# A change to a kernel

A Trainium2 kernel in raw Bass. Each change is traced through the code before it is run; then its result is given, and at the end why.

## The inputs

From the reference program:

~~~python
kernel_name = 'mk_adaln_d1_jaxref_r4_f7cf9a'
~~~

The reference program's inputs, by name, type and shape:

~~~text
L0_attn_x: float32 [4, 1024, 512]
L0_attn_ln1_g: float32 [512]
L0_attn_ln1_b: float32 [512]
L0_attn_ln2_g: float32 [512]
L0_attn_ln2_b: float32 [512]
L0_attn_tm_w: float32 [512]
L0_attn_tm_u: float32 [512]
L0_attn_tm_mu_r: float32 [512]
L0_attn_tm_mu_k: float32 [512]
L0_attn_tm_mu_v: float32 [512]
L0_attn_tm_Wr: float32 [512, 512]
L0_attn_tm_Wk: float32 [512, 512]
L0_attn_tm_Wv: float32 [512, 512]
L0_attn_tm_Wout: float32 [512, 512]
L0_attn_cm_mu_r: float32 [512]
L0_attn_cm_mu_k: float32 [512]
L0_attn_cm_Wr: float32 [512, 512]
L0_attn_cm_Wk: float32 [512, 512]
L0_attn_cm_Wv: float32 [512, 512]
L0_ffn_Wr: float32 [8, 512]
L0_ffn_Wg: float32 [8, 352, 512]
L0_ffn_Wu: float32 [8, 352, 512]
L0_ffn_Wd: float32 [8, 512, 352]
L0_ffn_Wsg: float32 [704, 512]
L0_ffn_Wsu: float32 [704, 512]
L0_ffn_Wsd: float32 [512, 704]
L0_c: float32 [4, 512]
L0_wmod: float32 [512, 3072]
~~~

## The kernel

This version passes the check below. Parts that the changes do not touch are left out, as marked.

~~~python
import math
from contextlib import ExitStack
import concourse.bass as bass
from concourse import mybir
ALU = mybir.AluOpType
ACT = mybir.ActivationFunctionType
AX = mybir.AxisListType
F32 = mybir.dt.float32
F32R = mybir.dt.float32r
I32 = mybir.dt.int32
P = 128
D = 512
C = D // P
B, T = 4, 1024
N = B * T
NT = N // P
TPB = T // P
EPS = 1e-5
E = 8
F = 352
FK = -(-F // P)
# ... lines 22 to 29 left out
SPLIT = 19
LAG = 4
# ... lines 32 to 40 left out
LN_1E8 = 18.420680743952367
# ... lines 42 to 46 left out
        self.sem = sem
        self.at = {name: i + 1 for i, name in enumerate(names)}
# ... lines 49 to 56 left out
    def __init__(self, pair, offset, count, first=0):
        self.pair, self.offset, self.count, self.first = pair, offset, count, first
# ... lines 59 to 67 left out
    def only(self, n):
        return self.pair is None and self.n == n
# ... lines 70 to 77 left out
ROUTED0 = 2 * SPLIT
# ... lines 79 to 150 left out
class Shelf:
    def __init__(self, nc, at):
        self.nc, self.at = nc, at
    def put(self, name, shape, dt=F32):
# ... lines 155 to 162 stand in the diff
    with eng.Fori(0, (high - low) // 2) as k:
        for j in range(2):
            body(Tile(k, low + j, NT))
    for t in range(high, JOIN):
        body(Tile(None, t, NT))
# ... lines 168 to 189 left out
def in_turn(*stages):
    def body(t):
        for stage_of, lag in stages:
            s = t.back(lag)
            if s.real():
                stage_of(s)
    lags = [lag for _, lag in stages]
    return max(0, -min(lags)), max(0, max(lags)), body
# ... lines 198 to 207 left out
        for stage_of, lag in stages:
# ... lines 209 to 212 left out
def build(nc, io, out):
    x_d = io["x"].rearrange("b t d -> (b t) d")
    out_d = out.rearrange("b t d -> (b t) d")
    def scratch(name, shape, dt=F32):
        return nc.dram_tensor(name, shape, dt).ap()
    mod_d = scratch("mod_rows", [B, 6 * D])
# ... lines 219 to 221 left out
    h3_d = scratch("h3_rows", [N, D])
# ... lines 223 to 226 left out
    with ctx:
        def sem(name):
            return ctx.enter_context(nc.semaphore(name))
# ... lines 230 to 233 left out
        def flat(ap):
            return ap.rearrange("p a b -> p (a b)")
        psum = [ctx.enter_context(nc.psum_tensor(f"bank{i}", [P, D], F32)) for i in range(8)]
# ... lines 237 to 254 left out
        vecs = consts.put("vecs", [P, 9, C])
# ... lines 256 to 259 left out
        G1, B1, G2, B2, MUR, MUK, MUV, MUR2, MUK2 = range(9)
        logits = consts.put("logits", [P, NT, 8])
        wrt = consts.put("wrt", [P, C, 8])
        wrt_hl = consts.put("wrt_hl", [P, C, 16], F32R)
        wrt_hi, wrt_lo = wrt_hl[:, :, 0:8], wrt_hl[:, :, 8:16]
# ... lines 265 to 280 stand in the diff
        mod1 = first.put("mod1", [P, B, 2, D])
        h_t = first.put("h_t", [P, 2, D])
        hh = first.put("hh", [P, 2, D])
# ... lines 284 to 290 stand in the diff
        z_t = stage[1][:, 0:D]
        sk_t = stage[1][:, D:2 * D]
        vk_t = stage[1][:, 2 * D:3 * D]
        rw_t = stage[1][:, 3 * D:4 * D]
# ... lines 295 to 300 stand in the diff
        zero_rows = first.put("zero_rows", [P, D])
# ... lines 302 to 305 left out
        mv1h = first.put("mv1h", [P, 2, 2])
# ... lines 307 to 315 stand in the diff
        for i in range(2):
            gu_hi.append(second.put(f"gu{i}_hi", [P, C, GU], F32R))
            gu_in.append(Shelf(nc, second.at).put(f"gu{i}_in", [P, C, GU]))
            gu_lo.append(second.put(f"gu{i}_lo", [P, C, GU], F32R))
# ... lines 320 to 332 left out
        second.at = max(second.at, w1_at + 8 * 4 * C * D + 4 * (2 * D + D + 8 * D))
# ... lines 334 to 345 left out
        sc_rows = second.put("sc_rows", [P, 2, D])
# ... lines 347 to 390 left out
        base = fourth.put("base", [P, NT, D])
# ... lines 392 to 402 left out
        steps_below = temp.put("steps_below", [P, NJ, E])
# ... lines 404 to 411 stand in the diff
        cb_out = raw[1][:, 0:4 * D].rearrange(by_pair, s=2, a=2)
        vec_in = sem("vec_in")
# ... lines 414 to 420 stand in the diff
        gb_in = sem("gb_in")
        x_in = pair_of_sems("x_in")
# ... lines 423 to 443 left out
        sc_out = pair_of_sems("sc_out")
        sc_last_in = pair_of_sems("sc_last_in")
        sc_last_out = sem("sc_last_out")
# ... lines 447 to 453 left out
        const_pool = sem("const_pool")
# ... lines 455 to 460 stand in the diff
        wsplit_lo = sem("wsplit_lo")
        lnx_vec = steps("lnx_vec", "stats", "moments")
        lnx_pool = steps("lnx_pool", "var", "rstd")
        lnh_vec = steps("lnh_vec", "scaled", "h", "stats", "moments")
# ... lines 465 to 512 left out
        route_vec = sem("route_vec")
# ... lines 514 to 530 left out
        SHARED_SPLITS = [("gu", 0), ("dn", 0), ("gu", 1), ("dn", 1)]
        SHARED_HI_STEP, SHARED_LO_STEP = [0, 2, 3, 4], [0, 3, 4, 5]
        def shared_split(part, i):
            return sh_split_lo, SHARED_SPLITS.index((part, i)) + 1
        def shared_halves(part, i):
            if part == "gu":
                return flat(gu_in[i][:]), flat(gu_hi[i][:]), flat(gu_lo[i][:])
# ... lines 538 to 546 stand in the diff
                pe.matmul(acc, act_hi[i], w_hi[i], start=(i == 0), stop=False)
                pe.matmul(acc, act_hi[i], w_lo[i], start=False, stop=False)
                last = pe.matmul(acc, act_lo[i], w_hi[i], start=False, stop=(i == chunks - 1))
            return last
        def chunks_of(ap, n=C):
            return [ap[:, c, :] for c in range(n)]
        def turn(pe, bank, rows):
            for c in range(C):
                last = pe.transpose(bank[:, c * P:(c + 1) * P], rows[:, c * P:(c + 1) * P], ident[:])
# ... lines 556 to 566 left out
        PS_LG = psum[3][:, F:F + 16]
        PS_RANK = psum[3][:, F + 16:F + 16 + (GT + 1) * E].rearrange("p (t e) -> p t e", e=E)
        def mod_t_ready(t):
            batch = t.n // TPB
            return mod_t_in[batch % 2], 16 * (batch // 2) + 16
# ... lines 572 to 580 stand in the diff
        PAD_ROWS_AT = len(GROUPS) * ROUTE_OPS + 3
        SHIFTS_AT = PAD_ROWS_AT + 35
# ... lines 583 to 593 left out
        def wait_a2(eng):
            eng.wait_ge(*lg_vec.done(NT - 1, "copied"))
            for p in range(2):
                eng.wait_ge(xres_out[p], 16 * (NT // 2))
                eng.wait_ge(h3_out[p], 16 * (NT // 2))
        def wait_routed(eng):
            for p in range(2):
                eng.wait_ge(ys_out[p], 16 * len(range(p, NU, 2)))
        PS_X, PS_G, PS_U, PS_H, PS_RT, PS_Y = psum[0], psum[1:3], psum[3:5], psum[5], psum[6], psum[7]
# ... lines 603 to 649 stand in the diff
                row = sp.snap(t.n * P) if t.pair is not None else t.n * P
                if t.back(2).real():
                    sp.wait_ge(*lnh_vec.done(t.back(2).n, "scaled"))
                sp.dma_start(x_t[:, t.p, :], x_d[bass.ds(row, P), :]).then_inc(x_in[t.p], 16)
# ... lines 654 to 662 left out
            def load_hin(t):
# ... lines 664 to 678 left out
            def first_x2(t):
# ... lines 680 to 683 left out
            def load_shared_gu(i):
                sp.dma_start(flat(gu_in[i][:]), io["sh_gu"][i]).then_inc(sw_in[i], 16)
            def shared_gate_up(t):
                if t.only(NT) or t.only(NT + 1):
# ... lines 688 to 694 stand in the diff
                sp.dma_start(dn_in[i][:, 0:whole, :],
                             io["sh_dn"][i][0:whole * P, :].rearrange("(k p) d -> p k d", p=P)).then_inc(sw_in[2 + i], 16)
                sp.dma_start(dn_in[i][0:F - whole * P, whole, :],
                             io["sh_dn"][i][whole * P:F, :]).then_inc(sw_in[2 + i], 16)
            def load_gb(batch):
                sp.dma_start(gb_t[:], mod_d[batch, 5 * D:6 * D].partition_broadcast(P)).then_inc(gb_in, 16)
# ... lines 701 to 752 left out
                sp.wait_ge(*base_vec.done(tile, "base"))
                sp.dma_start(xres_d[row:row + P, :], rs_t[:]).then_inc(rs_out, 16)
            def load_scattered(n):
                if n == 0:
                    sp.wait_ge(route_ones, 2)
                    sp.wait_ge(route_const, 4)
                if n >= 2:
                    sp.wait_ge(sc_out[n % 2], 32 * (n // 2))
                sp.wait_ge(h3_out[n % 2], 16 * (n // 2) + 16)
                sp.dma_start(sc_rows[:, n % 2, :], h3_d[n * P:(n + 1) * P, :]).then_inc(sc_in[n % 2], 16)
# ... lines 763 to 765 left out
            lead, _, channel_step = in_turn((load_mod, 0), (load_x2r, 0), (load_xr, 0), (load_shared, 0), (load_rs, LAG),
# ... lines 767 to 773 left out
            def time_step_and_gate_up(t):
                time_step(t)
# ... lines 776 to 782 stand in the diff
            for b in EARLY_BATCHES:
# ... lines 784 to 790 left out
            def load_gu(j):
                if j >= 2:
                    sp.wait_ge(*rw_lo_vec.done(j - 2, "gu_lo"))
                if j >= NJ:
                    load_raw_gu(sp, j % 2, io["sh_gu"][j - NJ])
                    return
                column = table_column(j)
                expert_of[j] = sp.value_load(eid[0:1, column:column + 1], min_val=0, max_val=E - 1)
                load_raw_gu(sp, j % 2, io["ex_gu"][bass.ds(expert_of[j], 1)].rearrange("a p c -> (a p) c"))
            def load_dn(j):
                if j >= 2:
                    sp.wait_ge(*rw_lo_vec.done(j - 2, "dn_lo"))
                if j >= NJ:
                    load_raw_dn(sp, j % 2, io["sh_dn"][j - NJ])
                else:
                    load_raw_dn(sp, j % 2, io["ex_dn"][bass.ds(expert_of[j], 1)].rearrange("a f d -> (a f) d"))
            def pad_rows(e):
                if e >= 2:
                    sp.wait_ge(pad_out[e % 2], 16 * (e // 2))
# ... lines 810 to 818 stand in the diff
            sp.wait_ge(*base_vec.done(FU - 1, "base"))
            sp.dma_start(xres_d[(FU - 1) * P:FU * P, :], rs_t[:]).then_inc(rs_out, 16)
            sp.wait_ge(pads_zero, 1)
# ... lines 822 to 841 stand in the diff
                first = sp.value_load(row_of_tile[0:1, column:column + 1], min_val=0,
                                      max_val=XS_ROWS - (P if is_single(j) else R))
                if k >= 2:
                    sp.wait_ge(*x_pe.done(k - 2, "turned"))
                sp.dma_start(ex_x[:, k % 2, :], xs_d[bass.ds(first + half * P, P), :]).then_inc(ex_in[k % 2], 16)
# ... lines 847 to 856 stand in the diff
                    sp.wait_ge(fb_in[n % 2], 16 * (n // 2))
                sp.dma_start(base[:, n, :], xres_d[n * P:(n + 1) * P, :]).then_inc(fb_in[n % 2], 16)
# ... lines 859 to 879 left out
            for n in range(2 * COMBINED_FIRST, NT):
                sp.wait_ge(*base_vec.done(n, "base"))
                sp.dma_start(out_d[n * P:(n + 1) * P, :], base[:, n, :]).then_inc(tail_out, 16)
# ... lines 883 to 886 left out
        def _(pool):
# ... lines 888 to 893 stand in the diff
            pool.memset(h1T[:, 1, :, P:P + 1], 0.0).then_inc(const_ready, 1)
            pool.wait_ge(const_pool, 2)
            pool.affine_select(out=ident[:], in_=ident[:], compare_op=ALU.not_equal, fill=1.0, base=0,
                               pattern=[[-1, P]], channel_multiplier=1).then_inc(const_ready, 1)
            pool.tensor_scalar(keep[:], keep_i[:], 0.0, None, ALU.is_gt).then_inc(const_ready, 1)
# ... lines 899 to 941 left out
            def scatter(n):
                pool.wait_ge(route_vec, (group_of(n) + 1) * ROUTE_OPS)
                pool.wait_ge(sc_in[n % 2], 16 * (n // 2) + 16)
                for k in range(2):
                    pool.indirect_dma_start(xs_d, bass.IndirectOffsetOnAxis(ap=slots[:, k, n:n + 1], axis=0),
                                            sc_rows[:, n % 2, :], None).then_inc(sc_out[n % 2], 16)
# ... lines 948 to 990 left out
            pool.iota(first_row_i[:, NPAIR:NJ, :], [[P, NSINGLE], [0, E]], base=0,
                      channel_multiplier=0).then_inc(table_const_i, 1)
            pool.wait_ge(table_const_i, 2)
# ... lines 994 to 1006 stand in the diff
            wait_routed(pool)
            for pair in range(NT // 2):
                for k, (rows, arrived) in enumerate(((cb_y1, y1_in), (cb_y2, y2_in))):
                    if pair >= 2:
                        pool.wait_ge(*(cb_vec.done(pair - 2, "both") if k else cb_act.done(pair - 2, "first")))
                    for a in range(2):
                        n = 2 * pair + a
                        pool.indirect_dma_start(rows[:, pair % 2, a, :], None, ys_d,
                                                bass.IndirectOffsetOnAxis(ap=out_slots[:, k, n:n + 1], axis=0)
# ... lines 1016 to 1030 stand in the diff
                    act.wait_ge(*mix_vec.done(t.back(1).n, "first_col"))
                for c in range(C):
                    last = act.activation(h1T[:, t.p, c, 1:P + 1], PS_T1[:, c * P:(c + 1) * P], ACT.Identity,
                                          bias=vecs[:, B1, c:c + 1], scale=vecs[:, G1, c:c + 1])
                last.then_inc(h1T_act.sem, 1)
            def mix_hi(t):
# ... lines 1037 to 1041 left out
            def sr(t):
# ... lines 1043 to 1046 left out
            def sk(t):
# ... lines 1048 to 1059 stand in the diff
                    act.wait_ge(*mix2_vec.done(t.back(1).n, "first_col"))
                for c in range(C):
                    last = act.activation(h2T[:, t.p, c, 1:P + 1], PS_T23[:, c * P:(c + 1) * P], ACT.Identity,
                                          bias=vecs[:, B2, c:c + 1], scale=vecs[:, G2, c:c + 1])
                last.then_inc(h2T_act.sem, 1)
# ... lines 1065 to 1176 left out
            def routed_x_hi(k):
                if k >= 2:
                    act.wait_ge(*u_pe.done(ROUTED0 + k - 2, "up"))
                else:
                    act.wait_ge(*u_pe.done(max(u for u in UNIT if UNIT[u].early and UNIT[u].x_slot == k), "up"))
                act.wait_ge(*x_pe.done(k, "turned"))
                act.activation(flat(ex_x_hi[k % 2]), PS_X[:], ACT.Copy).then_inc(x_act.sem, 1)
# ... lines 1184 to 1197 left out
                act.dma_start(ys_d[first:first + P, :], y_rows[:, k % 2, :]).then_inc(ys_out[k % 2], 16)
# ... lines 1199 to 1212 stand in the diff
                unit = UNIT[u]
# ... lines 1214 to 1226 left out
            def first_product(q):
# ... lines 1228 to 1236 left out
                for a in range(2):
                    n = 2 * q + a
                    last = act.activation(cb_out[:, p, a, :], cb_y1[:, p, a, :], ACT.Copy, scale=w1[:, n, :])
# ... lines 1240 to 1253 left out
                    store_y(NU - 2 + unit.half)
# ... lines 1255 to 1308 stand in the diff
            def x_moments(t):
                bridge(dve, 0, lnx_vec.done(t.n, "stats"))
# ... lines 1311 to 1316 stand in the diff
                                         ALU.mult).then_inc(lnh_vec.sem, 1)
            def h_of(t):
# ... lines 1319 to 1326 stand in the diff
                                         mod1[:, bass.ds(batch, 1), 0, :].rearrange("p a d -> p (a d)"), ALU.mult,
                                         ALU.add).then_inc(lnh_vec.sem, 1)
            def h_stats(t):
                dve.wait_ge(*lnh_vec.done(t.n, "h"))
                dve.bn_stats(st1h[:, t.p, :], h_t[:, t.p, :]).then_inc(lnh_vec.sem, 1)
            def h_moments(t):
                bridge(dve, 1, lnh_vec.done(t.n, "stats"))
                dve.bn_aggr(mv1h[:, t.p, :], st1h[:, t.p, :]).then_inc(lnh_vec.sem, 1)
            def hhat(t):
# ... lines 1336 to 1340 left out
            def first_col(t):
# ... lines 1342 to 1345 left out
            def mixes(t):
# ... lines 1347 to 1349 left out
                for m, mu in enumerate((MUR, MUK, MUV)):
                    for c in range(C):
                        last = dve.scalar_tensor_tensor(mix1[:, m, c, :], diff1[:, c, :], vecs[:, mu, c:c + 1],
                                                        h1T[:, t.p, c, 0:P], ALU.mult, ALU.add)
                last.then_inc(mix_vec.sem, 1)
            def mix_lo(t):
# ... lines 1356 to 1359 left out
            def z_of(t):
# ... lines 1361 to 1363 left out
                dve.tensor_tensor(z_t, PS_K[:], u_bc[:], ALU.add).then_inc(post_vec.sem, 1)
            def vk_of(t):
                dve.wait_ge(*rkv_pe.done(t.n, "v"))
                if t.back(1).real():
                    dve.wait_ge(*rw_pool.done(t.back(1).n, "rw"))
# ... lines 1369 to 1374 stand in the diff
            def x2_of(t):
# ... lines 1376 to 1386 stand in the diff
            def moments_2(t):
# ... lines 1388 to 1500 left out
                    dve.wait_ge(*base_vec.done(tile - 1, "base"))
# ... lines 1502 to 1699 left out
            def x_lo(k):
                dve.wait_ge(*x_act.done(k, "hi"))
                dve.tensor_tensor(flat(ex_x_lo[k % 2]), PS_X[:], flat(ex_x_hi[k % 2]).bitcast(F32),
                                  ALU.subtract).then_inc(x_vec.sem, 1)
# ... lines 1704 to 1709 left out
            def y_of_unit(k):
                if k >= 2:
                    dve.wait_ge(ys_out[k % 2], 16 * (k // 2))
                dve.wait_ge(*u_pe.done(ROUTED0 + k, "down"))
                dve.tensor_copy(y_rows[:, k % 2, :], PS_Y[:]).then_inc(y_row_vec.sem, 1)
# ... lines 1715 to 1722 stand in the diff
                hid_of(u)
                pieces(BEHIND_HID, u)
                if not unit.half:
                    if unit.n == FU:
# ... lines 1727 to 1732 stand in the diff
                if unit.k + 1 < NU:
                    x_lo(unit.k + 1)
# ... lines 1735 to 1744 left out
            def weighted(q):
# ... lines 1746 to 1748 left out
                for a in range(2):
                    last = dve.scalar_tensor_tensor(cb_out[:, p, a, :], cb_y2[:, p, a, :], w2[:, 2 * q + a, :],
# ... lines 1751 to 1792 left out
            hidlo_rows(UNITS - 1)
# ... lines 1794 to 1809 stand in the diff
                pe.wait_ge(*hh_vec.done(t.n, "hhat"))
                turn(pe, PS_T1, hh[:, t.p, :]).then_inc(t1_pe.sem, 1)
            def mixed_product(t, m, w, bank):
                return product(pe, bank[:], chunks_of(xm_hi[:, t.p, m]), chunks_of(xm_lo[:, t.p, m]),
                               chunks_of(hi[w]), chunks_of(lo[w]))
# ... lines 1815 to 1831 stand in the diff
                    pe.wait_ge(*rw_vec.done(t.back(1).n, "rw_lo"))
                pe.wait_ge(*rw_pool.done(t.n, "rw"))
                turn(pe, PS_TR, rw_t).then_inc(rw_pe.sem, 1)
# ... lines 1835 to 1844 stand in the diff
                    pe.wait_ge(*h2T_act.done(t.back(1).n, "h2T"))
# ... lines 1846 to 1852 left out
            def r2(t):
                if t.back(1).real():
# ... lines 1855 to 1860 stand in the diff
            def k2(t):
# ... lines 1862 to 1866 left out
                        chunks_of(lo["k2"])).then_inc(rk2_pe.sem, 1)
# ... lines 1868 to 1879 left out
                        chunks_of(lo["v2"])).then_inc(tk_pe.sem, 1)
# ... lines 1881 to 2033 left out
            def turn_rows(k):
                if k:
                    pe.wait_ge(*x_vec.done(k - 1, "lo"))
                pe.wait_ge(ex_in[k % 2], 16 * (k // 2) + 16)
                turn(pe, PS_X, ex_x[:, k % 2, :]).then_inc(x_pe.sem, 1)
# ... lines 2039 to 2048 stand in the diff
                if u == EARLY0 + 1:
# ... lines 2050 to 2077 left out
    io = {name: nc.dram_tensor("in_" + name, v.shape, mybir.dt.from_np(v.dtype), kind="ExternalInput").ap()
          for name, v in arrays.items()}
# ... lines 2080 to 2083 left out
~~~

## The check

Each version is built for the chip and then run in the instruction-level simulator with its race detector on. The run must end, and the outputs must be finite and agree with the reference within bounds. A version can fail by a data race, a semaphore race, a deadlock, NaN or inf, wrong values, a read of memory that it has not written, or a refusal by the build. The simulator fills memory that was never written with NaN and refuses most reads of bytes that still belong to an earlier tile.

## Change 1, to the kernel above

~~~diff
--- before.py
+++ after.py
@@ -155,8 +155,8 @@
         tensor = self.nc.alloc_sbuf_tensor_at(name, shape, dt, offset=self.at)
         self.at += -(-4 * math.prod(shape[1:]) // 32) * 32
         return tensor
-def time_mix(eng, lead, lag, body):
-    low = lag + 2 + lag % 2
+def time_mix(eng, lead, lag, body, low=None):
+    low = low or lag + 2 + lag % 2
     high = min(NT - lead, JOIN) // 2 * 2
     for t in range(-lead, low):
         body(Tile(None, t, NT))
@@ -265,16 +265,20 @@
         bridge_col = consts.put("bridge_col", [P, 4])
         W1 = ["r", "k", "v", "o"]
         W2 = ["r2", "k2", "v2"]
-        hi, lo = {}, {}
+        hi, lo, weight_in = {}, {}, {}
         w2_at = consts.at
         wmod = Shelf(nc, w2_at).put("wmod", [P, C, 6 * D])
         w2_shelf = Shelf(nc, w2_at)
         for w in W2:
-            hi[w], lo[w] = w2_shelf.put(f"w_{w}_hi", [P, C, D], F32R), w2_shelf.put(f"w_{w}_lo", [P, C, D], F32R)
+            hi[w] = w2_shelf.put(f"w_{w}_hi", [P, C, D], F32R)
+            weight_in[w] = Shelf(nc, w2_shelf.at).put(f"w_{w}_in", [P, C, D])
+            lo[w] = w2_shelf.put(f"w_{w}_lo", [P, C, D], F32R)
         w1_at = w2_shelf.at
         w1_shelf = Shelf(nc, w1_at)
         for w in W1:
-            hi[w], lo[w] = w1_shelf.put(f"w_{w}_hi", [P, C, D], F32R), w1_shelf.put(f"w_{w}_lo", [P, C, D], F32R)
+            hi[w] = w1_shelf.put(f"w_{w}_hi", [P, C, D], F32R)
+            weight_in[w] = Shelf(nc, w1_shelf.at).put(f"w_{w}_in", [P, C, D])
+            lo[w] = w1_shelf.put(f"w_{w}_lo", [P, C, D], F32R)
         first = w1_shelf
         x_t = first.put("x_t", [P, 2, D])
         xh = first.put("xh", [P, D])
@@ -284,7 +288,6 @@
         diff1 = first.put("diff1", [P, C, P])
         h1T = first.put("h1T", [P, 2, C, P + 1])
         xm_hi = first.put("xm_hi", [P, 2, 3, C, P], F32R)
-        last_stage = Shelf(nc, first.at).put("last_stage", [P, C * D])
         xm_lo = first.put("xm_lo", [P, 2, 3, C, P], F32R)
         stage = [first.put(f"stage{i}", [P, C * D]) for i in range(2)]
         mix1 = stage[0][:, 0:3 * D].rearrange("p (m c t) -> p m c t", m=3, c=C)
@@ -295,6 +298,8 @@
         sr_more = first.put("sr_more", [P, D])
         sr_t = [stage[0][:, 3 * D:4 * D], sr_more[:]]
         u_bc = first.put("u_bc", [P, D])
+        mod_home = Shelf(nc, first.at)
+        sa_rows, ca_rows = mod_home.put("sa_rows", [P, D]), mod_home.put("ca_rows", [P, D])
         rw_hi = first.put("rw_hi", [P, C, P], F32R)
         rw_lo = first.put("rw_lo", [P, C, P], F32R)
         hin_t = first.put("hin_t", [P, 2, D])
@@ -307,9 +312,13 @@
         rstd1h = first.put("rstd1h", [P, 2, 1])
         var1 = first.put("var1", [P, 2])
         cT = first.put("cT", [P, C, B])
+        ga_rows = first.put("ga_rows", [P, D])
         assert first.at <= nc.sbuf_usable_end
-        mod_rows = [ring[0:B, p, :] for ring in (h_t, hh, hin_t) for p in range(2)]
-        gate_sign, gate_neg = xh[0:B, :], flat(diff1[0:B, :, :])
+        ones_row = sr_more[0:1, 0:P]
+        SA, CA, GA, SB, CB, GB = range(6)
+        mod_rows = {SA: sa_rows[0:B, :], CA: ca_rows[0:B, :], GA: ga_rows[0:B, :], SB: hin_t[0:B, 0, :],
+                    CB: hin_t[0:B, 1, :], GB: ga_rows[0:B, :]}
+        gate_size = xh[0:B, :]
         second = Shelf(nc, w1_at)
         gu_hi, gu_lo, dn_hi, dn_lo = [], [], [], []
         gu_in, dn_in = [], []
@@ -404,8 +413,9 @@
         eid_f = temp.put("eid_f", [P, NJ, 1])
         row_f = temp.put("row_f", [P, NJ, 1])
         assert temp.at <= w2_at + 4 * (2 * RAW - D)
+        LAST_HOME = {24: 7, 25: 8, 26: 0, 27: 1, 28: 2, 29: 3, 30: 5, 31: 6}
         def last_rows(n):
-            return base[:, n - 26, :] if n < 30 else sc_rows[:, n % 2, :]
+            return base[:, LAST_HOME[n], :]
         by_pair = "p (s a d) -> p s a d"
         cb_y1 = raw[0][:, 0:4 * D].rearrange(by_pair, s=2, a=2)
         cb_y2 = raw[0][:, 4 * D:8 * D].rearrange(by_pair, s=2, a=2)
@@ -414,7 +424,7 @@
         c_in = sem("c_in")
         wmod_in = [sem(f"wmod_in{q}") for q in range(3)]
         u_in = sem("u_in")
-        w_in = [sem(f"w_in{i}") for i in range(3)]
+        w_in = [sem(f"w_in{i}") for i in range(len(W1))]
         mod_out = sem("mod_out")
         mod1_in = sem("mod1_in")
         mod_t_in = pair_of_sems("mod_t_in")
@@ -455,6 +465,7 @@
         const_ready = sem("const_ready")
         silu_c = sem("silu_c")
         mod_mm = sem("mod_mm")
+        mod_act = sem("mod_act")
         mod_vec = sem("mod_vec")
         u_ready = sem("u_ready")
         wsplit_hi = sem("wsplit_hi")
@@ -538,9 +549,10 @@
             return flat(dn_in[i][:]), flat(dn_hi[i][:]), flat(dn_lo[i][:])
         ORDER = W1 + W2
         NW = len(ORDER)
-        staged = [stage[i % 2][:] for i in range(NW - 1)]
-        staged.append(last_stage[:])
-        staged_in = [(w_in[i % 2], 16 * (i // 2) + 16) for i in range(NW - 1)] + [(w_in[2], 16)]
+        def weight_arrived(w):
+            return w_in[ORDER.index(w) % len(W1)], 16 * (ORDER.index(w) // len(W1)) + 16
+        def split_at(w):
+            return ORDER.index(w) + 1
         def product(pe, acc, act_hi, act_lo, w_hi, w_lo):
             chunks = len(act_hi)
             for i in range(chunks):
@@ -572,9 +584,16 @@
         def wait_h_rows(eng):
             for p in range(2):
                 eng.wait_ge(h_out[p], 16 * (NT // 2))
-        MOD_AT = [1, 2, 7, 8, 9, 14]
-        MOD_DONE = MOD_AT[-1]
-        CONSTS = 5
+        GATE_OPS = 4
+        MOD_BANK = {SA: psum[0], CA: psum[1], GA: psum[3], SB: psum[4], CB: psum[5], GB: psum[7]}
+        MOD_TURN = {SA: 1, CA: 2, GA: 5, SB: 6, CB: 7, GB: 8}
+        SPREAD_TURN = {SA: 3, CA: 4}
+        MOD_COPIED = {SA: 1, CA: 2, SB: 5, CB: 6}
+        SPREAD = psum[6:8]
+        SPLIT_IN_STEP = {-4: ["r", "k"], -2: ["v"], 0: ["o"], 5: ["r2"], 8: ["k2"], 11: ["v2"]}
+        GATE_IN_STEP = {1: GA, 3: GB}
+        SPLITS_DONE = 12
+        CONSTS = 6
         ROUTE_OPS = 25
         ROUTE_LESS_MAX, ROUTE_HOT, ROUTE_RANK = 2, 17, 19
         EARLY_BATCHES = range(FU // TPB, (SPLIT - 1) // TPB + 1)
@@ -603,47 +622,50 @@
         block = ctx.enter_context(nc.Block())
         @block.sync
         def _(sp):
-            names = ["ln1_g", "ln1_b", "ln2_g", "ln2_b", "mu_r", "mu_k", "mu_v", "mu_r2", "mu_k2"]
             def load_wmod(q):
                 for c in range(C):
                     sp.dma_start(wmod[:, c, 2 * q * D:2 * (q + 1) * D],
                                  io["wmod"][c * P:(c + 1) * P, 2 * q * D:2 * (q + 1) * D]).then_inc(wmod_in[q], 16)
-            def load_weight(i):
-                if 2 <= i < NW - 1:
-                    sp.wait_ge(wsplit_lo, i - 1)
-                sp.dma_start(staged[i].rearrange("p (c n) -> p c n", c=C),
-                             io["w_" + ORDER[i]].rearrange("(c p) n -> p c n", p=P)).then_inc(staged_in[i][0], 16)
-            def store_mod(m):
-                sp.wait_ge(mod_vec, MOD_AT[m])
-                sp.dma_start(mod_d[:, m * D:(m + 1) * D], mod_rows[m]).then_inc(mod_out, 16)
+            def load_weight(w):
+                sp.dma_start(weight_in[w][:], io["w_" + w].rearrange("(c p) n -> p c n", p=P)).then_inc(w_in[ORDER.index(w) % len(W1)], 16)
+            def store_mod(m, stored):
+                sp.dma_start(mod_d[:, m * D:(m + 1) * D], mod_rows[m]).then_inc(stored, 16)
             sp.dma_start(cT[:], io["cT"].rearrange("(c p) b -> p c b", p=P)).then_inc(c_in, 16)
+            sp.dma_start(x_t[:, 0, :], x_d[0:P, :]).then_inc(x_in[0], 16)
             load_wmod(0)
-            load_weight(0)
-            load_weight(1)
+            load_weight("r")
+            load_weight("k")
+            sp.dma_start(x_t[:, 1, :], x_d[P:2 * P, :]).then_inc(x_in[1], 16)
             load_wmod(1)
+            load_weight("v")
             load_wmod(2)
-            for t in range(2):
-                sp.dma_start(x_t[:, t, :], x_d[t * P:(t + 1) * P, :]).then_inc(x_in[t], 16)
-            store_mod(0)
-            store_mod(1)
-            for i in range(2, len(W1)):
-                load_weight(i)
-            sp.wait_ge(mod_out, 32)
-            for b in range(B):
-                sp.dma_start(flat(mod1[:, b]), mod_d[b, 0:2 * D].partition_broadcast(P)).then_inc(mod1_in, 16)
-            for m in range(2, 6):
-                store_mod(m)
-            for i in range(len(W1), NW - 1):
-                load_weight(i)
+            load_weight("o")
+            sp.dma_start(u_bc[:], io["u"].partition_broadcast(P)).then_inc(u_in, 16)
+            for m in (SA, CA):
+                sp.wait_ge(mod_act, MOD_COPIED[m])
+                store_mod(m, mod_out)
             sp.wait_ge(*lnh_vec.done(0, "scaled"))
             sp.dma_start(x_t[:, 0, :], x_d[2 * P:3 * P, :]).then_inc(x_in[0], 16)
-            sp.dma_start(u_bc[:], io["u"].partition_broadcast(P)).then_inc(u_in, 16)
-            sp.dma_start(wrt[:], io["wrT"].rearrange("(c p) e -> p c e", p=P)).then_inc(vec_in, 16)
-            for i, name in enumerate(names):
-                sp.dma_start(vecs[:, i, :], io[name].rearrange("(c p) -> p c", p=P),
-                             allow_slow_non_contiguous=True).then_inc(vec_in, 16)
-            load_weight(NW - 1)
-            sp.wait_ge(mod_out, 96)
+            sp.wait_ge(mod_out, 32)
+            for b in range(1, B):
+                sp.dma_start(flat(mod1[:, b]), mod_d[b, 0:2 * D].partition_broadcast(P)).then_inc(mod1_in, 16)
+            def later_mod(t):
+                if t.only(0):
+                    sp.wait_ge(mod_act, MOD_COPIED[CB])
+                    store_mod(SB, mod_out)
+                    store_mod(CB, mod_out)
+                    sp.wait_ge(mod_mm, MOD_TURN[GB])
+                    for w in W2:
+                        load_weight(w)
+                if t.only(2):
+                    sp.wait_ge(mod_out, 64)
+                    sp.wait_ge(mod_vec, GATE_OPS)
+                    store_mod(GA, mod_out)
+                if t.only(4):
+                    sp.wait_ge(mod_vec, 2 * GATE_OPS)
+                    store_mod(GB, mod_out)
+                if t.only(6):
+                    sp.wait_ge(mod_out, 96)
             def load_x(t):
                 if t.pair is None and t.n < 3:
                     return
@@ -688,7 +710,7 @@
                     sp.wait_ge(*rkv_pe.done(NT - 1, "v"))
                     load_shared_gu(t.n - NT)
             time_lead, time_lag, time_step = in_turn((store_x2, 3), (load_x, -5), (store_h, -3), (spare_rows, 0),
-                                                     (load_hin, 2), (first_x2, 0))
+                                                     (later_mod, 0), (load_hin, 2), (first_x2, 0))
             time_mix(sp, time_lead, time_lag, time_step)
             def load_shared_dn(i):
                 whole = FK - 1
@@ -776,7 +798,7 @@
                 shared_gate_up(t)
             joined(lead, time_lag, time_step_and_gate_up, channel_step_and_rows)
             def load_last_scattered(n):
-                sp.dma_start(last_rows(n), h3_d[n * P:(n + 1) * P, :]).then_inc(sc_last_in[n // 30], 16)
+                sp.dma_start(last_rows(n), h3_d[n * P:(n + 1) * P, :]).then_inc(sc_last_in[int(n >= 28)], 16)
             sp.wait_ge(*tk_pe.done(NT - 1, "cv"))
             def load_mod3(b, arrived):
                 sp.dma_start(mod3[:, b, :], mod_d[b, 5 * D:6 * D].partition_broadcast(P)).then_inc(arrived, 16)
@@ -810,9 +832,7 @@
                 first = sp.value_load(pad_row[0:1, e:e + 1], min_val=e * REGION, max_val=e * REGION + N)
                 sp.dma_start(xs_d[bass.ds(first, P), :], y_rows[:, 0, :]).then_inc(pad_out[e % 2], 16)
             wait_a2(sp)
-            for n in range(24, 26):
-                load_scattered(n)
-            for n in range(26, 30):
+            for n in range(24, NT):
                 load_last_scattered(n)
             for n in range(FU, FU + 2):
                 load_residual(n)
@@ -822,20 +842,14 @@
             sp.wait_ge(route_vec, PAD_ROWS_AT)
             for e in range(E // 2):
                 pad_rows(e)
-            for n in range(30, NT):
-                sp.wait_ge(sc_out[n % 2], 32 * 13)
-                load_last_scattered(n)
-            for e in range(E // 2, E):
-                pad_rows(e)
             sp.wait_ge(raw_pad, 2)
             sp.wait_ge(route_done, 1)
             load_gu(0)
             load_dn(0)
+            for e in range(E // 2, E):
+                pad_rows(e)
             for n in range(FU + 2, SPLIT):
                 load_residual(n)
-            sp.wait_ge(route_vec, SHIFTS_AT)
-            load_gu(1)
-            load_dn(1)
             def load_rows(k):
                 j, half = UNIT[ROUTED0 + k].load, UNIT[ROUTED0 + k].half
                 column = table_column(j)
@@ -847,10 +861,14 @@
             sp.wait_ge(h3T_out, 16 * NT)
             for p in range(2):
                 sp.wait_ge(pad_out[p], 16 * (E // 2))
-                sp.wait_ge(sc_out[p], 32 * 13)
-            sp.wait_ge(sc_last_out, 32 * (NT - 26))
-            for k in range(3):
+                sp.wait_ge(sc_out[p], 32 * 12)
+            sp.wait_ge(sc_last_out, 32 * (NT - 24))
+            for k in range(2):
                 load_rows(k)
+            sp.wait_ge(route_vec, SHIFTS_AT)
+            load_gu(1)
+            load_dn(1)
+            load_rows(2)
             sp.wait_ge(rs_out, 16 * FU)
             def load_base(n):
                 if n >= 2:
@@ -888,6 +906,7 @@
             pool.memset(ident[:], 0.0).then_inc(const_pool, 1)
             pool.iota(keep_i[:].rearrange("p (t c) -> p t c", c=C), [[0, NT // TPB], [1, TPB], [0, C]], base=0,
                       channel_multiplier=0).then_inc(const_pool, 1)
+            pool.memset(sr_more[:, 0:P], 1.0).then_inc(const_ready, 1)
             pool.memset(zero_rows[:], 0.0).then_inc(zeroed, 1)
             pool.memset(eps[:], EPS).then_inc(const_ready, 1)
             pool.memset(minus_half[:], -0.5).then_inc(const_ready, 1)
@@ -994,13 +1013,11 @@
             pool.tensor_copy(first_row[:], first_row_i[:]).then_inc(table_const, 1)
             def scatter_last(n):
                 pool.wait_ge(route_vec, (group_of(n) + 1) * ROUTE_OPS)
-                pool.wait_ge(sc_last_in[n // 30], 64 if n < 30 else 32)
+                pool.wait_ge(sc_last_in[int(n >= 28)], 64)
                 for k in range(2):
                     pool.indirect_dma_start(xs_d, bass.IndirectOffsetOnAxis(ap=slots[:, k, n:n + 1], axis=0),
                                             last_rows(n), None).then_inc(sc_last_out, 16)
-            for n in range(24, 26):
-                scatter(n)
-            for n in range(26, NT):
+            for n in range(24, NT):
                 scatter_last(n)
             pool.wait_ge(*rw_lo_vec.done(NJ, "dn_lo"))
             pool.wait_ge(slots_done, 1)
@@ -1016,15 +1033,48 @@
                                                 ).then_inc(arrived[pair % 2], 16)
         @block.scalar
         def _(act):
+            names = ["ln1_g", "ln1_b", "ln2_g", "ln2_b", "mu_r", "mu_k", "mu_v", "mu_r2", "mu_k2"]
+            def load_vector(i):
+                act.dma_start(vecs[:, i, :], io[names[i]].rearrange("(c p) -> p c", p=P),
+                              allow_slow_non_contiguous=True).then_inc(vec_in, 16)
+            def split_hi(w):
+                act.wait_ge(*weight_arrived(w))
+                act.activation(flat(hi[w][:]), flat(weight_in[w][:]), ACT.Copy).then_inc(wsplit_hi, 1)
+            def mod_row(m):
+                act.wait_ge(mod_mm, MOD_TURN[m])
+                act.activation(mod_rows[m], MOD_BANK[m][0:B, :], ACT.Copy,
+                               bias=1.0 if m in (CA, CB) else 0.0).then_inc(mod_act, 1)
+            def first_batch(m):
+                act.wait_ge(mod_mm, SPREAD_TURN[m])
+                act.activation(mod1[:, 0, m, :], SPREAD[m][:], ACT.Copy).then_inc(mod_act, 1)
             act.wait_ge(c_in, 16)
             act.activation(cT[:], cT[:], ACT.Silu).then_inc(silu_c, 1)
-            for i, w in enumerate(ORDER):
-                act.wait_ge(*staged_in[i])
-                if w == W2[0]:
-                    act.wait_ge(mod_mm, 6)
-                act.activation(flat(hi[w][:]), staged[i], ACT.Copy).then_inc(wsplit_hi, 1)
-            act.wait_ge(vec_in, 160)
-            act.activation(wrt_hi, wrt[:], ACT.Copy).then_inc(wsplit_hi, 1)
+            for i in (G1, B1, MUR, MUK, MUV):
+                load_vector(i)
+            split_hi("r")
+            mod_row(SA)
+            split_hi("k")
+            mod_row(CA)
+            for m in (SA, CA):
+                first_batch(m)
+            act.wait_ge(vec_in, 80)
+            for i in (G2, B2, MUR2, MUK2):
+                load_vector(i)
+            act.dma_start(wrt[:], io["wrT"].rearrange("(c p) e -> p c e", p=P)).then_inc(vec_in, 16)
+            def opening(t):
+                if t.only(-2):
+                    split_hi("v")
+                if t.only(-1):
+                    mod_row(SB)
+                    mod_row(CB)
+                    split_hi("o")
+                for step, weights in SPLIT_IN_STEP.items():
+                    if step > 0 and t.only(step - 1):
+                        for w in weights:
+                            split_hi(w)
+                if t.only(SPLITS_DONE - 2):
+                    act.wait_ge(vec_in, 160)
+                    act.activation(wrt_hi, wrt[:], ACT.Copy).then_inc(wsplit_hi, 1)
             def h1T_of(t):
                 act.wait_ge(*t1_pe.done(t.n, "turned"))
                 if t.back(1).real():
@@ -1048,12 +1098,17 @@
                 act.wait_ge(*post_vec.done(t.n, "z"))
                 act.activation(sk_t, z_t, ACT.Sigmoid).then_inc(sk_act.sem, 1)
             def rwhi(t):
+                if t.only(0):
+                    act.wait_ge(mod_out, 32)
                 if t.back(1).real():
                     act.wait_ge(*rw_pe.done(t.back(1).n, "out"))
                 act.wait_ge(*rw_pe.done(t.n, "turned"))
                 act.activation(flat(rw_hi[:]), PS_TR[:], ACT.Copy).then_inc(rw_act.sem, 1)
-            time_lead, time_lag, time_step = in_turn((sk, 1), (sr, 0), (rwhi, 2), (mix_hi, -1), (h1T_of, -2))
-            time_mix(act, time_lead, time_lag, time_step)
+            time_lead, time_lag, stages_of = in_turn((sk, 1), (sr, 0), (rwhi, 2), (mix_hi, -1), (h1T_of, -2))
+            def time_step(t):
+                stages_of(t)
+                opening(t)
+            time_mix(act, time_lead, time_lag, time_step, SPLITS_DONE)
             def h2T_of(t):
                 act.wait_ge(*t2_pe.done(t.n, "turned"))
                 if t.back(1).real():
@@ -1199,14 +1254,13 @@
             for u in range(EARLY0, ROUTED0):
                 unit = UNIT[u]
                 hidhi(u - 1)
-                if u == ROUTED0 - 1:
-                    routed_x_hi(0)
                 for piece in HI_FIRST[u]:
                     expert_hi(*piece)
                 silu(u, unit.slot)
                 if unit.half and unit.n + 2 < SPLIT:
                     act.wait_ge(*u_pe.done(u, "up"))
                     load_turned(unit.n + 2)
+            routed_x_hi(0)
             act.wait_ge(h3T_out, 16 * NT)
             expert_hi(0, "dn")
             for u in range(ROUTED0, LATE0):
@@ -1255,54 +1309,40 @@
             hidhi(UNITS - 1)
         @block.vector
         def _(dve):
-            def split_lo(i):
-                w = ORDER[i]
-                dve.wait_ge(wsplit_hi, i + 1)
-                dve.tensor_tensor(flat(lo[w][:]), staged[i], flat(hi[w][:]).bitcast(F32),
+            def split_lo(w):
+                dve.wait_ge(wsplit_hi, split_at(w))
+                dve.tensor_tensor(flat(lo[w][:]), flat(weight_in[w][:]), flat(hi[w][:]).bitcast(F32),
                                   ALU.subtract).then_inc(wsplit_lo, 1)
-            def mod_row(m):
-                dve.wait_ge(mod_mm, m + 1)
-                step = MOD_AT[m - 1] if m else 0
-                if m in (GA, GB):
-                    dve.wait_ge(mod_vec, step)
-                    dve.tensor_scalar(gate_sign, psum[m][0:B, :], 0.0, 2.0, ALU.is_ge, ALU.mult).then_inc(mod_vec, 1)
-                    dve.tensor_scalar(gate_neg, psum[m][0:B, :], -1.0, 0.25, ALU.mult, ALU.max).then_inc(mod_vec, 1)
-                    dve.wait_ge(mod_vec, step + 2)
-                    dve.tensor_scalar(gate_sign, gate_sign, -1.0, None, ALU.add).then_inc(mod_vec, 1)
-                    dve.tensor_tensor(gate_neg, psum[m][0:B, :], gate_neg, ALU.max).then_inc(mod_vec, 1)
-                    dve.wait_ge(mod_vec, step + 4)
-                    dve.tensor_tensor(mod_rows[m], gate_sign, gate_neg, ALU.mult).then_inc(mod_vec, 1)
-                else:
-                    dve.tensor_scalar(mod_rows[m], psum[m][0:B, :], 1.0 if m in (CA, CB) else 0.0, None,
-                                      ALU.add).then_inc(mod_vec, 1)
-            SA, CA, GA, SB, CB, GB = range(6)
-            split_lo(0)
-            split_lo(1)
-            mod_row(SA)
-            mod_row(CA)
-            mod_row(GA)
-            split_lo(2)
-            mod_row(SB)
-            mod_row(CB)
-            mod_row(GB)
-            split_lo(3)
+            def gate_row(m):
+                bank, rows = MOD_BANK[m][0:B, :], mod_rows[m]
+                step = GATE_OPS * (m == GB)
+                dve.wait_ge(mod_mm, MOD_TURN[m])
+                if m == GB:
+                    dve.wait_ge(mod_out, 80)
+                    dve.wait_ge(mod_vec, GATE_OPS)
+                dve.tensor_scalar(rows, bank, 0.0, 2.0, ALU.is_ge, ALU.mult).then_inc(mod_vec, 1)
+                dve.tensor_scalar(gate_size, bank, -1.0, 0.25, ALU.mult, ALU.max).then_inc(mod_vec, 1)
+                dve.wait_ge(mod_vec, step + 2)
+                dve.tensor_tensor(gate_size, bank, gate_size, ALU.max).then_inc(mod_vec, 1)
+                dve.wait_ge(mod_vec, step + 3)
+                dve.scalar_tensor_tensor(rows, rows, -1.0, gate_size, ALU.add, ALU.mult).then_inc(mod_vec, 1)
+                dve.wait_ge(mod_vec, step + 4)
             dve.wait_ge(const_ready, CONSTS)
-            dve.wait_ge(mod_vec, MOD_DONE)
-            dve.wait_ge(mod1_in, 16 * B)
-            def split_staged(t):
-                if t.pair is None and t.n == 0:
-                    for i in range(len(W1), NW - 1):
-                        split_lo(i)
-                    dve.wait_ge(wsplit_lo, NW - 1)
-            def split_last(t):
-                if t.pair is None and t.n == 0:
-                    split_lo(NW - 1)
+            def opening(t):
+                if t.pair is not None:
+                    return
+                for w in SPLIT_IN_STEP.get(t.offset, ()):
+                    split_lo(w)
+                if t.offset in GATE_IN_STEP:
+                    gate_row(GATE_IN_STEP[t.offset])
+                if t.only(-1):
+                    dve.wait_ge(u_in, 16)
+                    dve.tensor_scalar(u_bc[:], u_bc[:], LN_1E8, None, ALU.add).then_inc(u_ready, 1)
+                if t.only(0):
+                    dve.wait_ge(u_ready, 1)
+                if t.only(SPLITS_DONE - 1):
                     dve.wait_ge(wsplit_hi, NW + 1)
                     dve.tensor_tensor(wrt_lo, wrt[:], wrt_hi.bitcast(F32), ALU.subtract).then_inc(wsplit_lo, 1)
-                    dve.wait_ge(u_in, 16)
-                    dve.wait_ge(wsplit_lo, NW + 1)
-                    dve.tensor_scalar(u_bc[:], u_bc[:], LN_1E8, None, ALU.add).then_inc(u_ready, 1)
-                    dve.wait_ge(u_ready, 1)
             def x_stats(t):
                 dve.wait_ge(x_in[t.p], 16 * t.half + 16)
                 dve.bn_stats(st1[:, t.p, :], x_t[:, t.p, :]).then_inc(lnx_vec.sem, 1)
@@ -1311,6 +1351,10 @@
                 dve.bn_aggr(mv1[:, t.p, :], st1[:, t.p, :]).then_inc(lnx_vec.sem, 1)
             def scaled(t):
                 batch = t.n // TPB
+                if t.only(0):
+                    dve.wait_ge(mod_act, SPREAD_TURN[CA])
+                elif t.only(TPB):
+                    dve.wait_ge(mod1_in, 16 * (B - 1))
                 dve.wait_ge(*lnx_vec.done(t.n, "moments"))
                 dve.scalar_tensor_tensor(xh[:], x_t[:, t.p, :], mv1[:, t.p, 0:1],
                                          mod1[:, bass.ds(batch, 1), 1, :].rearrange("p a d -> p (a d)"), ALU.subtract,
@@ -1319,8 +1363,6 @@
                 batch = t.n // TPB
                 if t.back(2).real():
                     dve.wait_ge(h_out[t.p], 16 * t.half)
-                elif t.n == 0:
-                    dve.wait_ge(mod_out, 96)
                 dve.wait_ge(*lnx_pool.done(t.n, "rstd"))
                 dve.wait_ge(*lnh_vec.done(t.n, "scaled"))
                 dve.scalar_tensor_tensor(h_t[:, t.p, :], xh[:], rstd1[:, t.p, :],
@@ -1369,6 +1411,8 @@
                 dve.wait_ge(*sk_act.done(t.n, "sk"))
                 dve.tensor_tensor(vk_t, PS_V[t.p][:], sk_t, ALU.mult).then_inc(post_vec.sem, 1)
             def rwlo(t):
+                if t.only(0):
+                    dve.wait_ge(mod_out, 32)
                 dve.wait_ge(*rw_act.done(t.n, "rw_hi"))
                 dve.tensor_tensor(flat(rw_lo[:]), PS_TR[:], flat(rw_hi[:]).bitcast(F32),
                                   ALU.subtract).then_inc(rw_vec.sem, 1)
@@ -1376,11 +1420,20 @@
                 dve.wait_ge(*rw_pe.done(t.n, "out"))
                 dve.wait_ge(hin_in[t.p], 16 * t.half + 16)
                 dve.tensor_tensor(hin_t[:, t.p, :], PS_O[:], hin_t[:, t.p, :], ALU.add).then_inc(x2_vec.sem, 1)
-            time_lead, time_lag, time_step = in_turn(
+            time_lead, time_lag, later_stages = in_turn(
                 (first_col, -1), (z_of, 1), (x2_of, 3), (x_stats, -4), (scaled, -3), (hhat, -2), (h_of, -3),
-                (x_moments, -4), (split_last, -1), (mixes, -1), (h_stats, -3), (vk_of, 1), (rwlo, 2), (h_moments, -3),
-                (split_staged, -3), (mix_lo, -1))
-            time_mix(dve, time_lead, time_lag, time_step)
+                (x_moments, -4), (mixes, -1), (h_stats, -3), (vk_of, 1), (rwlo, 2), (h_moments, -3),
+                (mix_lo, -1))
+            _, _, first_stages = in_turn(
+                (first_col, -1), (hhat, -2), (scaled, -3), (h_of, -3), (h_stats, -3), (h_moments, -3),
+                (x_stats, -4), (x_moments, -4), (mixes, -1), (mix_lo, -1))
+            def time_step(t):
+                if t.pair is None and t.offset < 0:
+                    first_stages(t)
+                else:
+                    later_stages(t)
+                opening(t)
+            time_mix(dve, time_lead, time_lag, time_step, SPLITS_DONE)
             def stats_2(t):
                 dve.wait_ge(x2_in[t.p], 16 * t.half + 16)
                 dve.bn_stats(st2[:, t.p, :], x2_t[:, t.p, :]).then_inc(ln2_vec.sem, 1)
@@ -1715,8 +1768,6 @@
             for u in range(EARLY0, ROUTED0):
                 unit = UNIT[u]
                 hidlo_rows(u - 1)
-                if u == ROUTED0 - 1:
-                    x_lo(0)
                 pieces(BEFORE_HID, u)
                 for piece in LO_BEFORE[u]:
                     expert_lo(*piece)
@@ -1727,6 +1778,7 @@
                         base_fused(FU - 1, 2 * FU - 1, True)
                     else:
                         base_of(unit.n - 1)
+            x_lo(0)
             expert_lo(0, "dn")
             for u in range(ROUTED0, LATE0):
                 unit = UNIT[u]
@@ -1794,16 +1846,27 @@
             base_of(NT - 1)
         @block.tensor
         def _(pe):
-            pe.wait_ge(silu_c, 1)
-            for m in range(6):
-                if m % 2 == 0:
-                    pe.wait_ge(wmod_in[m // 2], 16 * C)
+            def mod_product(m):
+                pe.wait_ge(wmod_in[m // 2], 16 * C)
                 for c in range(C):
-                    last = pe.matmul(psum[m][0:B, :], cT[:, c, :], wmod[:, c, m * D:(m + 1) * D], start=(c == 0),
+                    last = pe.matmul(MOD_BANK[m][0:B, :], cT[:, c, :], wmod[:, c, m * D:(m + 1) * D], start=(c == 0),
                                      stop=(c == C - 1))
                 last.then_inc(mod_mm, 1)
+            pe.wait_ge(silu_c, 1)
             pe.wait_ge(const_ready, CONSTS)
-            pe.wait_ge(mod_vec, MOD_DONE)
+            for m in (SA, CA):
+                mod_product(m)
+            for m in (SA, CA):
+                pe.wait_ge(mod_act, MOD_COPIED[m])
+                pe.matmul(SPREAD[m][:], ones_row, mod_rows[m][0:1, :], start=True, stop=True).then_inc(mod_mm, 1)
+            mod_product(GA)
+            def opening(t):
+                if t.only(-2):
+                    mod_product(SB)
+                if t.only(-1):
+                    mod_product(CB)
+                    pe.wait_ge(mod_act, SPREAD_TURN[CA])
+                    mod_product(GB)
             def t1(t):
                 if t.back(1).real():
                     pe.wait_ge(*h1T_act.done(t.back(1).n, "h1T"))
@@ -1815,17 +1878,22 @@
             def r(t):
                 if t.back(1).real():
                     pe.wait_ge(*sr_act.done(t.back(1).n, "sr"))
-                if t.pair is None and t.n == 0:
-                    pe.wait_ge(wsplit_lo, NW + 1)
+                if t.only(0):
+                    pe.wait_ge(wsplit_lo, split_at("r"))
                 pe.wait_ge(*mix_vec.done(t.n, "mix_lo"))
                 mixed_product(t, 0, "r", PS_R).then_inc(rkv_pe.sem, 1)
             def k(t):
                 if t.back(1).real():
                     pe.wait_ge(*post_vec.done(t.back(1).n, "z"))
+                if t.only(0):
+                    pe.wait_ge(wsplit_lo, split_at("k"))
                 mixed_product(t, 1, "k", PS_K).then_inc(rkv_pe.sem, 1)
             def v(t):
                 if t.back(2).real():
                     pe.wait_ge(*post_vec.done(t.back(2).n, "vk"))
+                if t.only(0):
+                    pe.wait_ge(wsplit_lo, split_at("v"))
+                    pe.wait_ge(mod_act, MOD_COPIED[CB])
                 mixed_product(t, 2, "v", PS_V[t.p]).then_inc(rkv_pe.sem, 1)
             def trw(t):
                 if t.back(1).real():
@@ -1835,10 +1903,16 @@
             def o(t):
                 if t.back(1).real():
                     pe.wait_ge(*x2_vec.done(t.back(1).n, "x2"))
+                if t.only(0):
+                    pe.wait_ge(wsplit_lo, split_at("o"))
+                    pe.wait_ge(mod_vec, GATE_OPS)
                 pe.wait_ge(*rw_vec.done(t.n, "rw_lo"))
                 product(pe, PS_O[:], chunks_of(rw_hi), chunks_of(rw_lo), chunks_of(hi["o"]),
                         chunks_of(lo["o"])).then_inc(rw_pe.sem, 1)
-            time_lead, time_lag, time_step = in_turn((r, 0), (trw, 2), (k, 0), (t1, -2), (v, 0), (o, 2))
+            time_lead, time_lag, stages_of = in_turn((r, 0), (trw, 2), (k, 0), (t1, -2), (v, 0), (o, 2))
+            def time_step(t):
+                stages_of(t)
+                opening(t)
             time_mix(pe, time_lead, time_lag, time_step)
             def t2(t):
                 if t.back(1).real():
@@ -1855,6 +1929,7 @@
                     pe.wait_ge(*post2_act.done(t.back(1).n, "sr2"))
                 else:
                     pe.wait_ge(*sr_act.done(NT - 1, "sr"))
+                    pe.wait_ge(wsplit_lo, NW + 1)
                 pe.wait_ge(*mix2_vec.done(t.n, "mix_lo"))
                 product(pe, PS_R2[:], chunks_of(xm2_hi[:, 0]), chunks_of(xm2_lo[:, 0]), chunks_of(hi["r2"]),
                         chunks_of(lo["r2"])).then_inc(rk2_pe.sem, 1)
@@ -2039,10 +2114,10 @@
             for u in range(EARLY0, UNITS):
                 if ROUTED0 <= u < LATE0 - 1:
                     turn_rows(u + 1 - ROUTED0)
-                elif u == ROUTED0 - 1:
-                    turn_rows(0)
                 turn_hid(u - 1)
                 up(u)
+                if u == ROUTED0 - 1:
+                    turn_rows(0)
                 if u == EARLY0:
                     fused_last_down(u - 1)
                     continue
~~~

### Trace

1. The hunks, in order.
 - `time_mix` gains `low=None`.
 - Weights get `weight_in[w]` on the bytes of `lo[w]`; `last_stage` goes.
 - `sa_rows`/`ca_rows` lie on `rw_hi`/`rw_lo`; `ga_rows` is new; `mod_rows` becomes a dict; `ones_row` lies in `sr_more`; `gate_size` in `xh`.
 - `last_rows` uses `base` slots through `LAST_HOME`.
 - `w_in` becomes four semaphores; `mod_act` is added.
 - Count tables, bank tables and `CONSTS = 6`.
 - SP prologue reordered; `later_mod` joins the time loop.
 - Tail scatter, pad, weight and row loads reordered.
 - Pool: `sr_more` memset; `scatter_last` for 24 to 31.
 - ACT: vector loads, `split_hi`, `mod_row`, `first_batch`, `opening`.
 - DVE: `gate_row`, `opening`, new waits, two stage orders.
 - PE: `mod_product`, spread matmuls, `opening`, first-tile waits; `turn_rows(0)` moves.

2. Constants. Printed `const_ready` increments: `sr_more`, eps, minus_half, h1T column, ident, keep. That is 6 and equals `CONSTS`. PE waits for it before reading `ones_row`.

3. `mod_mm` on PE: SA 1, CA 2, spreads 3 and 4, GA 5, then step -2 SB 6, step -1 CB 7 and GB 8. This equals `MOD_TURN` and `SPREAD_TURN`. `mod_act` on ACT: SA 1, CA 2, first batches 3 and 4, SB 5, CB 6, as `MOD_COPIED` says. DVE's `mod_act` wait of `SPREAD_TURN[CA]` = 4 also matches.

4. Spread matmul: K=1, M=128, N=512 fp32, one bank, both operands at partition 0. Row 0 is batch 0. GB reuses `psum[7]` after `mod_act` 4, so the spread has been read. The later use of 3, 4, 5 and 7 depends on bank names that are left out; `v` waits for CB's copy and `o` for `GATE_OPS`, which fits banks 4/5 and 3.

5. Weights. r, k, v, o take `w_in[0..3]` at 16; r2, k2, v2 take 0, 1, 2 at 32. Can r2's increments meet r's wait? SP issues r2 after `mod_act` 6, and ACT passed r, k and v before that. No. W2 overlays `wmod` (48 KiB each): the loads follow `mod_mm` 8, after PE's last read. The `wsplit_hi` and `wsplit_lo` orders are r, k, v, o, r2, k2, v2, wrt, eight in all; DVE waits `split_at(w)` before subtracting in place over the input. ACT splits r2 at step 4, k2 at 7, v2 at 10; DVE at 5, 8, 11. Both pass `low=12`, so those steps are unrolled.

6. Aliases. `rwhi(0)` waits for `mod_out` 32, the SA and CA stores. Can SB's store help meet it? SP waits for 32 itself before `later_mod(0)`, so it cannot. `rwlo` has the same wait. `hin_t` holds SB and CB: SP step 2 runs `later_mod` (wait 64) before `load_hin(0)`. Closed.

7. Gate rows. At step 1 DVE writes GA, `mod_vec` 1 to 4; each read of a fresh result is behind a wait at 2 or 3. `gate_size` in `xh` follows `h_stats`, which waited for `h`. GB at step 3 waits for `mod_out` 80 before rewriting `ga_rows`. SP step 2 waits for `mod_vec` 4 and stores GA; it needs DVE only up to step 2, so there is no cycle. Arithmetic: (2·[g≥0] − 1)·max(|g|, 0.25), unchanged.

8. SP's `later_mod` by hand. Lags are 3, -5, -3, 0, 0, 2, 0, so `time_lead` = 5 and `time_lag` = 3. The call is `time_mix(sp, time_lead, time_lag, time_step)`, with no fifth argument: `low` = 3 + 2 + 1 = 6. Static steps are `range(-5, 6)`, ending at 5. Steps 0, 2 and 4 fire: SB/CB stored, GA stored, then GB stored after `mod_vec` 8.

9. Step 6 is the first body of `eng.Fori`, built as `Tile(k, low + j, NT)`. Its `pair` is `k`. `only` returns `self.pair is None and self.n == n`, hence False while the body is traced. Later static tiles begin at `high`, far past 6. So `if t.only(6): sp.wait_ge(mod_out, 96)` emits nothing.

10. Does another wait cover the GB store? The old SP wait of 96 and DVE's wait of 96 in `h_of` are both deleted. Remaining printed waits on `mod_out` are 32, 64 and 80. GA is covered: DVE's 80 comes before later DVE progress that SP awaits. The store that takes the count from 80 to 96 has no waiter. `mod_vec` 8 only orders the store's source and its issue.

11. Consequence in DRAM: `load_gb` reads `mod_d[batch, 5 * D:6 * D]`, and `load_mod3` reads the same columns. Both are SP DMAs after the GB store on the same queue. The Trainium skill's DMA page states that two DMAs on one queue are not ordered in that way; only the completion semaphore orders a dependent read. These read-after-write pairs have no wait on the store's own semaphore between them. In SBUF, `ga_rows` lies in the first shelf above `w1_at`, and `second` restarts at `w1_at`; a later buffer over those bytes may also lack an order with the store's source read. The exact overlap is in left-out lines.

12. Could a step-4 wait by another engine imply 96? ACT, PE and DVE lines printed have none. A left-out `mod_out` wait cannot be excluded, though the old SP wait made one unnecessary.

13. Remaining places. `scaled(8)` occurs at DVE step 5, static, and waits for 48 = 16·3. `vec_in`: 80, then 5 more loads to 160. Tail: 24 to 27 give 64 on one semaphore, 28 to 31 give 64 on the other; `sc_out` 32·12 per parity and `sc_last_out` 32·8 agree. `load_rows(2)` needs `turned(0)`, which PE issues after the last early `up`; `load_gu(1)` is ahead of it on SP. No cycle is visible. Whether the `base` slots in `LAST_HOME` are free rests on left-out lines.

14. Weighing: counts, splits and gate arithmetic close. The missing wait of step 9 is certain at build time and leaves no wait on the store's own semaphore between GB's DRAM rows and their readers. The data would probably have landed by then, so the values may be right, but the race detector should report the pair. A data race is the forecast; the doubt is a left-out wait or how the detector treats one queue.

Verdict before the run: it fails with a data race (chance of passing: 14 in 100).

### Result

The version failed with a semaphore race.

~~~text
SemaphoreRace: The program ends on core 0 but no engine of the core is ordered after these semaphore increments. Wait for each on core 0 before the program ends (a plain Pool drain also waits for Pool's own DMAs):
  semaphore $110 mod_out: SP (I-307) (incremented it to 96)
~~~

## Trying a fix

Step 9 finds this fault: `t.only(6)` never emits its wait. The message's SP instruction I-307, which takes `mod_out` to 96, is therefore the GB store issued at step 4. The wait must be emitted at a static SP step after that store; step 5 is one.

~~~diff
--- before.py
+++ after.py
@@ -665,5 +665,5 @@
                     sp.wait_ge(mod_vec, 2 * GATE_OPS)
                     store_mod(GB, mod_out)
-                if t.only(6):
+                if t.only(5):
                     sp.wait_ge(mod_out, 96)
             def load_x(t):
~~~

SP unrolls steps -5 to 5, so step 5 emits the wait for all six stores, 6 times 16 = 96. It orders the last increment, the later reads of GB's columns and, through SP, the reuse of `ga_rows`. The GB store is already issued and needs no later work, so no cycle arises. The risk is a second fault in the reordered tail or in left-out lines that the first message hid. Chance of passing: 79 in 100.

The patched version passed the check.

The run passed, so the wait at step 5 orders the sixth `mod_out` store and no fault hidden behind it appeared; the patched version was not run on a chip. The patch cures the fault and keeps the whole change. SP waits one step sooner than the change meant: in step 5 the wait comes after `load_x` and before `load_hin`. The printed code shows no other place to mend.

## Why change 1 failed

The rule comes from the message: before the program ends, some engine must be ordered after each DMA's semaphore increment. Before the change, an unconditional wait on SP and one in DVE's `h_of` under `elif t.n == 0:` protected the last store.

On a chip too, `load_gb` reads GB's columns by DMA with no wait on the store's completion semaphore. The data would likely have landed by then; not run.

The trace in hindsight. Steps 8 to 10 found the cause. Step 14 went wrong in naming the class: "the race detector should report the pair". It expected a report on the DRAM bytes shared by the GB store and `load_gb`. The result names only the semaphore. It comes where the program ends, so no report on the DRAM pair came before it.

What the printed code showed directly was the bare increment. Step 10 itself said that the store "that takes the count from 80 to 96 has no waiter". The check's list has semaphore races as a class of their own, and a DMA's increment that no engine is ordered after before the program ends belongs there. Step 12's reserve about an unseen wait is settled by the message: no engine is ordered after the increment.

The other counts recheck: `mod_mm` 8, `mod_act` 6, `vec_in` 160, `wsplit_lo` 8. The patched version passed with all of them unchanged.

To carry over. When a wait moves into a stage guarded by `t.only(n)`, compute that engine's own `low` and confirm that step n plus the stage's lag is unrolled. If it is not, the wait was for a DMA's increment, and nothing else orders an engine after that increment before the program ends, the version has a semaphore race.
